# Splitting the first key expansion between two engines and starting the MoE prologue inside the attention tail

A Trainium2 kernel in raw Bass, reviewed for correctness before it was run.

## The reference

~~~python
import numpy as np
import jax
import jax.numpy as jnp
def _softmax(x, axis=-1):
    return jax.nn.softmax(x, axis=axis)
def _gelu(x):
    return jax.nn.gelu(x, approximate=True)
def _silu(x):
    return jax.nn.silu(x)
def _sigmoid(x):
    return jax.nn.sigmoid(x)
def _layernorm(x, axis=-1, eps=1e-05):
    m = jnp.mean(x, axis=axis, keepdims=True)
    v = jnp.var(x, axis=axis, keepdims=True)
    return (x - m) / jnp.sqrt(v + eps)
def _scatter_add(tgt, idx, src, axis=0):
    return tgt.at[idx].add(src)
def _segment_sum(src, seg, n):
    return jax.ops.segment_sum(src, seg, n)
kernel_name = 'mk_flamingo_gated_d1_seqx_r8_5738bb'
def setup_inputs(seed: int=0):
    np.random.seed(seed)
    _w = jnp.asarray
    def _rec_inputs():
        import jax
        import jax.numpy as jnp
        _rk = jax.random.key(seed)
        x = 7.22e-05 + 1 * jax.random.normal(jax.random.fold_in(_rk, 1), (32, 128, 128), jnp.float32)
        _lenS = 128 - jax.random.randint(jax.random.fold_in(_rk, 7), (32,), 0, max(1, 128 // 4) + 1, jnp.int32)
        _lenS2 = 77 - jax.random.randint(jax.random.fold_in(_rk, 8), (32,), 0, max(1, 77 // 4) + 1, jnp.int32)
        _ctx_1024P = jax.random.normal(jax.random.fold_in(_rk, 11), (32, 16, 128), jnp.float32)
        _ctx_1024c = jax.random.dirichlet(jax.random.fold_in(_rk, 511), 0.3 * jnp.ones((16,), jnp.float32), (32, 77))
        _ctx_1024t = jnp.einsum('bsk,bkd->bsd', _ctx_1024c, _ctx_1024P)
        _ctx_1024t = _ctx_1024t * jax.lax.rsqrt(jnp.mean(jnp.square(_ctx_1024t)) + 1e-12) * 0.953939
        ctx_1024 = 4.13588e-05 + 0.999923 * (_ctx_1024t + 0.3 * jax.random.normal(jax.random.fold_in(_rk, 611), (32, 77, 128), jnp.float32))
        _g = jax.random.normal(jax.random.fold_in(_rk, 9001), (2, 1), jnp.float32)
        _g = jnp.sign(_g) * jnp.maximum(jnp.abs(_g), 1.0) + (_g == 0) * 1.0
        g_xattn = _g[0]
        g_ffn = _g[1]
        return (x, ctx_1024, g_xattn, g_ffn)
    x, ctx_1024, g_xattn, g_ffn = _rec_inputs()
    def _L0_xattn_setup():
        import jax, jax.numpy as jnp
        import numpy as np
        D_MODEL = 128
        H = 16
        D_K = D_MODEL // H
        key = jax.random.key(seed)
        ks = jax.random.split(key, 7)
        B, S = (4, 256)
        q = jax.random.normal(ks[0], (B, S, D_MODEL), dtype=jnp.float32)
        k = jax.random.normal(ks[1], (B, S, D_MODEL), dtype=jnp.float32)
        v = jax.random.normal(ks[2], (B, S, D_MODEL), dtype=jnp.float32)
        scale = 1.0 / np.sqrt(D_MODEL)
        w_q = jax.random.normal(ks[3], (D_MODEL, D_MODEL), dtype=jnp.float32) * scale
        w_k = jax.random.normal(ks[4], (D_MODEL, D_MODEL), dtype=jnp.float32) * scale
        w_v = jax.random.normal(ks[5], (D_MODEL, D_MODEL), dtype=jnp.float32) * scale
        w_o = jax.random.normal(ks[6], (D_MODEL, D_MODEL), dtype=jnp.float32) * scale
        return {'q': q, 'k': k, 'v': v, 'w_q': w_q, 'w_k': w_k, 'w_v': w_v, 'w_o': w_o}
    _L0_xattn_all = _L0_xattn_setup()
    _L0_xattn_in = {k: v for k, v in _L0_xattn_all.items() if k in ('w_q', 'w_k', 'w_v', 'w_o')}
    del _L0_xattn_all
    def _L0_ffn_setup():
        import jax, jax.numpy as jnp
        import numpy as np
        D_MODEL = 128
        D_FF = 512
        NUM_M = 2
        E_ROUTER = 8 * NUM_M - 1
        D_FF_R = D_FF // NUM_M
        TOP_K = NUM_M * 2 - 1
        B, T = (2, 256)
        def _expert_stack(x, W1, b1, W2, b2):
            h = jax.nn.gelu(jnp.einsum('btd,edf->ebtf', x, W1) + b1[:, None, None, :], approximate=False)
            return jnp.einsum('ebtf,efd->ebtd', h, W2) + b2[:, None, None, :]
        key = jax.random.key(seed)
        ks = jax.random.split(key, 12)
        s = lambda fan_in: 1.0 / np.sqrt(fan_in)
        x = jax.random.normal(ks[0], (B, T, D_MODEL), dtype=jnp.float32)
        sW1 = jax.random.uniform(ks[1], (1, D_MODEL, D_FF), jnp.float32, -s(D_MODEL), s(D_MODEL))
        sb1 = jax.random.uniform(ks[2], (1, D_FF), jnp.float32, -s(D_MODEL), s(D_MODEL))
        sW2 = jax.random.uniform(ks[3], (1, D_FF, D_MODEL), jnp.float32, -s(D_FF), s(D_FF))
        sb2 = jax.random.uniform(ks[4], (1, D_MODEL), jnp.float32, -s(D_FF), s(D_FF))
        rW1 = jax.random.uniform(ks[5], (E_ROUTER, D_MODEL, D_FF_R), jnp.float32, -s(D_MODEL), s(D_MODEL))
        rb1 = jax.random.uniform(ks[6], (E_ROUTER, D_FF_R), jnp.float32, -s(D_MODEL), s(D_MODEL))
        rW2 = jax.random.uniform(ks[7], (E_ROUTER, D_FF_R, D_MODEL), jnp.float32, -s(D_FF_R), s(D_FF_R))
        rb2 = jax.random.uniform(ks[8], (E_ROUTER, D_MODEL), jnp.float32, -s(D_FF_R), s(D_FF_R))
        gW = jax.random.uniform(ks[9], (D_MODEL, E_ROUTER), jnp.float32, -s(D_MODEL), s(D_MODEL))
        gb = jax.random.uniform(ks[10], (E_ROUTER,), jnp.float32, -s(D_MODEL), s(D_MODEL))
        return {'x': x, 'sW1': sW1, 'sb1': sb1, 'sW2': sW2, 'sb2': sb2, 'rW1': rW1, 'rb1': rb1, 'rW2': rW2, 'rb2': rb2, 'gW': gW, 'gb': gb}
    _L0_ffn_all = _L0_ffn_setup()
    _L0_ffn_in = {k: v for k, v in _L0_ffn_all.items() if k in ('sW1', 'sb1', 'sW2', 'sb2', 'rW1', 'rb1', 'rW2', 'rb2', 'gW', 'gb')}
    del _L0_ffn_all
    return {'x': x, 'ctx_1024': ctx_1024, 'g_xattn': g_xattn, 'g_ffn': g_ffn, 'L0_xattn_w_q': _L0_xattn_in['w_q'], 'L0_xattn_w_k': _L0_xattn_in['w_k'], 'L0_xattn_w_v': _L0_xattn_in['w_v'], 'L0_xattn_w_o': _L0_xattn_in['w_o'], 'L0_ffn_sW1': _L0_ffn_in['sW1'], 'L0_ffn_sb1': _L0_ffn_in['sb1'], 'L0_ffn_sW2': _L0_ffn_in['sW2'], 'L0_ffn_sb2': _L0_ffn_in['sb2'], 'L0_ffn_rW1': _L0_ffn_in['rW1'], 'L0_ffn_rb1': _L0_ffn_in['rb1'], 'L0_ffn_rW2': _L0_ffn_in['rW2'], 'L0_ffn_rb2': _L0_ffn_in['rb2'], 'L0_ffn_gW': _L0_ffn_in['gW'], 'L0_ffn_gb': _L0_ffn_in['gb']}
def reference(x, ctx_1024, g_xattn, g_ffn, L0_xattn_w_q, L0_xattn_w_k, L0_xattn_w_v, L0_xattn_w_o, L0_ffn_sW1, L0_ffn_sb1, L0_ffn_sW2, L0_ffn_sb2, L0_ffn_rW1, L0_ffn_rb1, L0_ffn_rW2, L0_ffn_rb2, L0_ffn_gW, L0_ffn_gb):
    import jax
    import jax.numpy as jnp
    def _L0_xattn_ref(q, k, v, w_q, w_k, w_v, w_o):
        import jax, jax.numpy as jnp
        import numpy as np
        D_MODEL = 128
        H = 16
        D_K = D_MODEL // H
        B, S, _ = q.shape
        def proj(x, w):
            y = jnp.einsum('bsd,ed->bse', x, w)
            return y.reshape(B, -1, H, D_K).transpose(0, 2, 1, 3)
        query = proj(q, w_q)
        key_ = proj(k, w_k)
        value = proj(v, w_v)
        scores = jnp.einsum('bhqd,bhkd->bhqk', query, key_) / jnp.sqrt(jnp.float32(D_K))
        attn = jax.nn.softmax(scores, axis=-1)
        x = jnp.einsum('bhqk,bhkd->bhqd', attn, value)
        x = x.transpose(0, 2, 1, 3).reshape(B, S, H * D_K)
        return jnp.einsum('bsd,ed->bse', x, w_o)
    def _L0_ffn_ref(x, sW1, sb1, sW2, sb2, rW1, rb1, rW2, rb2, gW, gb):
        import jax, jax.numpy as jnp
        import numpy as np
        D_MODEL = 128
        D_FF = 512
        NUM_M = 2
        E_ROUTER = 8 * NUM_M - 1
        D_FF_R = D_FF // NUM_M
        TOP_K = NUM_M * 2 - 1
        B, T = (2, 256)
        def _expert_stack(x, W1, b1, W2, b2):
            h = jax.nn.gelu(jnp.einsum('btd,edf->ebtf', x, W1) + b1[:, None, None, :], approximate=False)
            return jnp.einsum('ebtf,efd->ebtd', h, W2) + b2[:, None, None, :]
        shared_enc = _expert_stack(x, sW1, sb1, sW2, sb2).sum(0)
        weights = jax.nn.softmax(x @ gW + gb, axis=-1)
        topv, topi = jax.lax.top_k(weights, TOP_K)
        gated = (jax.nn.one_hot(topi, E_ROUTER, dtype=weights.dtype) * topv[..., None]).sum(axis=-2)
        router_out = _expert_stack(x, rW1, rb1, rW2, rb2)
        router_enc = jnp.einsum('ebtd,bte->btd', router_out, gated)
        return shared_enc + router_enc + x
    x = x + jnp.tanh(g_xattn[0]) * _L0_xattn_ref(_layernorm(x, axis=-1), ctx_1024, ctx_1024, L0_xattn_w_q, L0_xattn_w_k, L0_xattn_w_v, L0_xattn_w_o)
    x = x + jnp.tanh(g_ffn[0]) * _L0_ffn_ref(_layernorm(x, axis=-1), L0_ffn_sW1, L0_ffn_sb1, L0_ffn_sW2, L0_ffn_sb2, L0_ffn_rW1, L0_ffn_rb1, L0_ffn_rW2, L0_ffn_rb2, L0_ffn_gW, L0_ffn_gb)
    return x
_drawn_inputs = setup_inputs
def setup_inputs(seed=0):
    import zlib
    import numpy as np
    out = dict(_drawn_inputs(seed))
    spreads = {}
    factors = {'L0_ffn_rb1': 3.745}
    for name, (base, spread) in spreads.items():
        noise = np.random.default_rng([zlib.crc32(name.encode()), seed]).standard_normal(out[name].shape)
        drawn = base * np.exp(spread * noise) if base else spread * noise
        out[name] = jnp.asarray(drawn.astype(out[name].dtype))
    for name, factor in factors.items():
        out[name] = (out[name] * factor).astype(out[name].dtype)
    return out
~~~

## The kernel before

This version passed the check below.

Parts that the change does not touch are left out, as marked.

~~~python
import math
from contextlib import ExitStack
import concourse.bass as bass
from concourse import mybir
P = 128
F32 = mybir.dt.float32
F32R = mybir.dt.float32r
ALU = mybir.AluOpType
ACT = mybir.ActivationFunctionType
AX = mybir.AxisListType
EPS = 1e-5
def flamingo_kernel(nc, x, ctxT, g_xattn, g_ffn, wqT, wkT, wvT, woT, w_chunks, b1_cols, b2_rows,
                    gW, gb, ident, head_of_row, gate_rows, rev_idx, out):
    B, S, D = x.shape
    KP = ctxT.shape[1] // B
    KV = KP - 1
    H, DK = 16, 8
    HQ = P // DK // 4
    GB = 4
    NG = B // GB
    GT = GB * S
    E = gW.shape[1]
    NCH = w_chunks.shape[2]
    CR, CS = 2, 4
    AHEAD = 3
    ROUTE = 27
    assert NCH == CS + E * CR
    SCALE = float(DK) ** -0.5
    BODY = 2 * GB
    LEAD = 3
    HG = H // HQ
    KS = 3 * HQ * DK
    HH = H // 2
    VB = HH * (P + DK) + P // 2
    NF = 4
    PIECES = ((0, None, None), (1, None, 2), (None, None, None), (None, 3, None))
    PARTS = (((0, 1, 2, 3), (), ()), ((), (), (4,)), ((5,), (6,), (7,)), ((), (), ()))
    GR = HQ * DK
    with ExitStack() as ctx:
        def sb(name, shape, dt=F32):
            return ctx.enter_context(nc.sbuf_tensor(name, shape, dt))
        def sem(name):
            return ctx.enter_context(nc.semaphore(name))
# ... lines 44 to 100 left out
        psum = ctx.enter_context(nc.psum_tensor("psum", [P, 8, 512], F32))
# ... lines 102 to 106 left out
        o_ps = [[psum[:, 6 + r, p * S:(p + 1) * S] for p in range(2)] for r in range(2)]
        passed = sem("passed")
        w_in = sem("w_in")
        x_in = sem("x_in")
        moe_in = sem("moe_in")
        zeroed = sem("zeroed")
        fill_zeroed = sem("fill_zeroed")
        tanh_done = sem("tanh_done")
        ln1_var = sem("ln1_var")
        ln1_rstd = sem("ln1_rstd")
        xn_ready = sem("xn_ready")
        front_done = sem("front_done")
        parts_out = sem("parts_out")
        xT_out = sem("xT_out")
        v_out = sem("v_out")
        front_hi = sem("front_hi")
        k_heads_ready = sem("k_heads_ready")
        v_den_ready = sem("v_den_ready")
        id_ready = sem("id_ready")
        s_done = sem("s_done")
        max_done = sem("max_done")
        mT_done = sem("mT_done")
        m_ready = sem("m_ready")
        st_done = sem("st_done")
        exp_done = sem("exp_done")
        av_done = sem("av_done")
        den_out = sem("den_out")
        rden_done = sem("rden_done")
        on_ready = sem("on_ready")
        wo_done = sem("wo_done")
# ... lines 137 to 179 left out
        def front_bank(g, j):
            return psum[:, 5 + j % 3, :] if isinstance(g, int) and g == 0 else f_ps
        def prep_bank(i, o, bank):
            return 5 if isinstance(i, int) and i * 2 + o == 0 else bank
        def below(i, o, limit):
            return not isinstance(i, int) or i * BODY + o < limit
        def walk_groups(eng, group):
# ... lines 187 to 192 left out
        def _(sp):
# ... lines 194 to 204 left out
            for dst, src in ((w_kT, wkT), (ident_sb, ident), (w_qT, wqT), (w_vT, wvT), (head_mask, head_of_row), (w_oT, woT)):
                sp.dma_start(dst[:], src).then_inc(w_in, 16)
            load_group(0, 1)
            sp.wait_ge(fill_zeroed, 2)
# ... lines 209 to 219 left out
            def load_weights(i, r):
                p = i * 4 + r
                if not isinstance(i, int) or i > 0:
                    sp.wait_ge(w_split, (i * 4 + (r - 3)) * 2)
                    sp.sem_inc(passed, 1)
                sp.dma_start(w_raw[r], w_chunks[:, :, bass.ds(p * 2, 2), :]).then_inc(w_raw_in[r], 16)
# ... lines 226 to 231 left out
            def group(i, o):
# ... lines 233 to 237 left out
                sp.wait_ge(y_out, (j + 1) * 16)
                sp.sem_inc(out_free, 1)
            sp.sem_inc(out_free, 2)
            walk_groups(sp, group)
        @block.gpsimd
        def _(pool):
            pool.memset(half_pow[:], -0.5)
            pool.memset(euler[:], math.e)
            pool.memset(max_cols[:].bitcast(F32), 0.0)
            pool.memset(probs[:], 0.0)
            pool.memset(k_stack[:], -1.0).then_inc(zeroed, 1)
            def rstd(g):
                pool.wait_ge(ln1_var, g + 1)
                nc.gpsimd.tensor_tensor(rstd1[:], var1[:], half_pow[:, 0:GB], ALU.pow).then_inc(ln1_rstd, 1)
            def expand_k(g, u):
                pool.wait_ge(parts_out, (g * 2 + 1) * HG)
                pool.sem_inc(passed, 1)
                for hh in range(HQ):
                    ins = nc.gpsimd.tensor_scalar(k_heads[:, u, :, hh, :], k_stack[:], head_mask[:, hh:hh + 1], 1.0, ALU.mult, ALU.mult)
                ins.then_inc(k_heads_ready, 1)
            def place_v(i, o):
                n = i * BODY + o
                u, b = o // GB % 2, o % GB
                pool.wait_ge(v_out, i * 2 + (o // GB + 1))
                pool.sem_inc(passed, 1)
                if o >= 2:
                    pool.wait_ge(av_done, n * 2 - 2)
                    pool.sem_inc(passed, 1)
                for p in range(2):
                    dst = v_den[0:KV, o % 2, p, p * 64:p * 64 + HH * (P + DK)].rearrange("k (h c) -> k h c", h=HH)[:, :, 0:DK]
# ... lines 268 to 271 left out
            rstd(0)
            pool.wait_ge(w_in, 6 * 16)
            expand_k(0, 0)
            pool.memset(v_den[:], 0.0).then_inc(zeroed, 1)
# ... lines 276 to 294 left out
            rstd2_of(0, slice(0, GB))
            pool.wait_ge(st_done, B * HG)
            for p in range(NCH // 2):
                if p == 4:
# ... lines 299 to 301 left out
                pool.wait_ge(w_raw_in[p % 4], (p // 4 + 1) * 16)
                nc.gpsimd.tensor_scalar(w_hi[:, :, chunks, :], w_raw[p % 4], 1.0, 1.0, ALU.mult, ALU.mult).then_inc(w_split, 1)
                pool.wait_ge(w_split, p * 2 + 1)
                nc.gpsimd.tensor_tensor(w_lo[:, :, chunks, :], w_raw[p % 4], w_hi[:, :, chunks, :].bitcast(F32), ALU.subtract).then_inc(w_split, 1)
            def group(i, o):
                j = i * 2 + o
# ... lines 308 to 313 left out
        def _(act):
            def leading(i, gi, unit):
# ... lines 316 to 319 left out
                if hg == 0:
                    act.wait_ge(front_done, g * NF + (j + 1))
                for r in (1, 0) if j == 0 else (2, 0):
                    if j == 0:
# ... lines 324 to 327 left out
            def denominators(i, o):
                n = i * BODY + o
                act.wait_ge(av_done, n * 2 + 2)
                if o >= 1:
                    act.wait_ge(rden_done, n)
                lower, upper = o_ps[o % 2]
                nc.scalar.activation(den[0:64, :], lower[64:128, :], ACT.Copy)
                nc.scalar.activation(den[64:128, :], upper[0:64, :], ACT.Copy).then_inc(den_out, 1)
            act.wait_ge(w_in, 6 * 16)
            nc.scalar.activation(ident_r[:], ident_sb[:], ACT.Copy).then_inc(id_ready, 1)
            act.wait_ge(zeroed, 1)
            for unit in range(2 * HG):
                leading(0, 0, unit)
            act.wait_ge(moe_in, 9 * 16)
            nc.scalar.activation(tanh_g[:], gates[:], ACT.Tanh).then_inc(tanh_done, 1)
            act.wait_ge(fill_zeroed, 2)
            def max_rows(i, o):
                u, b = o // GB % 2, o % GB
                act.wait_ge(mT_done, i * BODY + (o + 1))
                for g in range(HG):
                    ins = nc.scalar.activation(q_stack[KS:KS + HQ, u, g, b * S:(b + 1) * S], m_ps[g * GR:g * GR + HQ, 0:S], ACT.Copy)
                ins.then_inc(m_ready, 1)
            def x2_leading(i, o):
                act.wait_ge(x2T_done, i * 2 + (o + 1))
                nc.scalar.activation(x2_hi[:, o % 2, :], psum[:, prep_bank(i, o, 6), :], ACT.Copy).then_inc(x2_hi_ready, 1)
            def exps(i, o, g):
                n = i * BODY + o
                act.wait_ge(st_done, n * 4 + (g + 1))
                if g == 0 and o >= 2:
                    act.wait_ge(av_done, n * 2 - 2)
                nc.scalar.activation(probs[0:KV, o % 2, g * 512:(g + 1) * 512], st_ps[g % 2][0:KV, :],
                                     ACT.Exp, scale=SCALE).then_inc(exp_done, 1)
            def slot(i, o):
                parts = PARTS[o % GB] if below(i, o, B - GB) else ((), (), ())
                if o >= 2 and below(i, o, B + 2):
                    denominators(i, o - 2)
                if below(i, o, B):
                    exps(i, o, 0)
                    exps(i, o, 1)
                for unit in parts[0]:
                    leading(i, o // GB + 1, unit)
                if below(i, o, B):
                    exps(i, o, 2)
                    exps(i, o, 3)
                for unit in parts[1]:
                    leading(i, o // GB + 1, unit)
                if below(i, o + 1, B):
                    max_rows(i, o + 1)
                for unit in parts[2]:
                    leading(i, o // GB + 1, unit)
                if not below(i, o, B + 1):
                    if i * BODY + o == B + 1:
                        x2_leading(0, 0)
            max_rows(0, 0)
            walk(act, slot)
            def logits_turned_out(i, o):
                act.wait_ge(lgT_done, i * 2 + (o + 1))
                nc.scalar.activation(lgT, psum[0:E, prep_bank(i, o, 7), :], ACT.Copy).then_inc(lgT_out, 1)
            def exp_logits(i, o):
                act.wait_ge(route_step, (i * 2 + o) * ROUTE + 3)
                nc.scalar.activation(weights[:], logits[:], ACT.Exp).then_inc(soft_exp, 1)
            def gelu(i, o, c):
                m = (i * 2 + o) * NCH + c
                act.wait_ge(l1_done, m + 1)
                if c < CS:
                    dst = hid_gated[(2 * o + c) % 4]
                    if isinstance(m, int) and m < 4:
                        act.wait_ge(av_done, B * 2)
                    else:
                        act.wait_ge(h_lo_ready, m - 3)
                else:
                    dst = hid[:, c % 2, :]
                    before = (i * 2 + o) * (NCH - CS) + (c - CS - 1)
                    if not isinstance(before, int) or before > 0:
                        act.wait_ge(h_gated, before)
                nc.scalar.activation(dst, psum[:, c % 2, :], ACT.Gelu, bias=b1c[:, c:c + 1]).then_inc(gelu_done, 1)
            def leading_h(i, o, c):
                m = (i * 2 + o) * NCH + c
                if c < CS:
                    act.wait_ge(gelu_done, m + 1)
                else:
                    act.wait_ge(h_gated, (i * 2 + o) * (NCH - CS) + (c - CS + 1))
                if not isinstance(m, int) or m >= 4:
                    act.wait_ge(l2_done, m - 3)
                nc.scalar.activation(h_hi[:, (2 * o + c) % 4, :], hid_gated[(2 * o + c) % 4], ACT.Copy).then_inc(h_hi_ready, 1)
            def gates_out(i, o):
                act.wait_ge(gT_done, i * 2 + (o + 1))
                nc.scalar.activation(gatesT[0:32 + E + 1, o % 2, :], psum[0:32 + E + 1, prep_bank(i, o, 7), :], ACT.Copy).then_inc(gT_out, 1)
            def group(i, o):
                last = isinstance(i, int) and i * 2 + o == NG - 1
                for c in range(NCH):
                    if c + 1 < NCH:
                        gelu(i, o, c + 1)
                    elif not last:
                        gelu(i, o + 1, 0)
                    leading_h(i, o, c)
                    if not last:
                        if c == 3:
                            x2_leading(i, o + 1)
                        if c == 7:
                            logits_turned_out(i, o + 1)
                        if c == 33:
                            gates_out(i, o + 1)
                    if isinstance(i, int) and i * 2 + o == 0 and c == 2:
                        gates_out(0, 0)
            logits_turned_out(0, 0)
            exp_logits(0, 0)
            gelu(0, 0, 0)
            walk_groups(act, group)
        @block.vector
        def _(dve):
            def front_copy(i, gi, j):
                g = i * 2 + gi
                ps = front_bank(g, j)
                dve.wait_ge(front_done, g * NF + (j + 1))
                if j == 1:
                    nc.vector.tensor_copy(xnT[:], ps).then_inc(xT_out, 1)
                else:
                    nc.vector.tensor_copy(v_all[0:KV, gi % 2, :], ps[0:KV, :]).then_inc(v_out, 1)
            def trailing(i, gi, unit):
                g = i * 2 + gi
                u = gi % 2
                j, hg = unit // HG * 2, unit % HG
                src = front_bank(g, j)[hg * GR:(hg + 1) * GR]
                dve.wait_ge(front_hi, g * (2 * HG) + (unit + 1))
                if j == 0:
                    ins = nc.vector.tensor_tensor(k_stack[2 * GR:3 * GR, hg, :].bitcast(F32R), src[:, 0:GB * KP],
                                                  k_stack[0:GR, hg, :], ALU.subtract)
                else:
                    ins = nc.vector.tensor_tensor(q_stack[GR:2 * GR, u, hg, :], src,
                                                  q_stack[0:GR, u, hg, :].bitcast(F32), ALU.subtract)
                ins.then_inc(parts_out, 1)
            def ln1_stats(i, gi):
                g = i * 2 + gi
# ... lines 462 to 473 left out
            def ln1_apply(i, gi):
                g = i * 2 + gi
                dve.wait_ge(ln1_rstd, g + 1)
                for b in range(GB):
                    ins = nc.vector.tensor_scalar(xn[:, b, :], x_all[:, bass.ds(g * GB + b, 1), :].rearrange("p a d -> p (a d)"),
                                                  mv1[:, b, 0:1], rstd1[:, b:b + 1], ALU.subtract, ALU.mult)
                ins.then_inc(xn_ready, 1)
            nc.vector.memset(q_stack[KS:P, :, :, :].bitcast(F32), 0.0).then_inc(fill_zeroed, 1)
            ln1_stats(0, 0)
            ln1_apply(0, 0)
            nc.vector.memset(b2[:], 0.0).then_inc(fill_zeroed, 1)
            dve.wait_ge(zeroed, 1)
            for unit in range(HG):
                trailing(0, 0, unit)
            front_copy(0, 0, 1)
            nc.vector.memset(gatesT[:].bitcast(F32), 0.0).then_inc(gates_fill, 1)
            nc.vector.memset(gate_cols[:].bitcast(F32), 0.0).then_inc(gates_fill, 1)
            dve.wait_ge(gates_fill, 2)
            nc.vector.memset(gate_cols[:, :, :, E:E + 1].bitcast(F32), 1.0).then_inc(gates_fill, 1)
            for unit in range(HG, 2 * HG):
                trailing(0, 0, unit)
            front_copy(0, 0, 3)
            ln1_stats(0, 1)
            def maxima(i, o, g):
                n = i * BODY + o
                if o >= 2 and g == 0:
                    dve.wait_ge(mT_done, n - 1)
                dve.wait_ge(s_done, n * 4 + (g + 1))
                nc.vector.tensor_reduce(max_cols[:, o % 2, g * GR:g * GR + HQ],
                                        s_ps[g % 2][:, 0:HQ * KP].rearrange("q (h k) -> q h k", h=HQ), AX.X, ALU.max).then_inc(max_done, 1)
            def tile(n):
                return x_all[:, bass.ds(n, 1), :].rearrange("p a d -> p (a d)")
            def residual(i, o):
                n = i * BODY + o
                dve.wait_ge(wo_done, n + 1)
                nc.vector.scalar_tensor_tensor(tile(n), y_ps, tanh_g[:, 0:1], tile(n), ALU.mult, ALU.add).then_inc(x1_done, 1)
            def residual_stats(i, o):
                n = i * BODY + o
# ... lines 512 to 514 left out
            def invert(i, o):
                dve.wait_ge(den_out, i * BODY + (o + 1))
                nc.vector.reciprocal(r_den[:], den[:]).then_inc(rden_done, 1)
            def normalise(i, o):
# ... lines 519 to 523 left out
                nc.vector.tensor_tensor(onT[0:64, o % 2, :], lower[0:64, :], r_den[0:64, :], ALU.mult)
                nc.vector.tensor_tensor(onT[64:128, o % 2, :], upper[64:128, :], r_den[64:128, :], ALU.mult).then_inc(on_ready, 1)
            for g in range(HG):
                maxima(0, 0, g)
            dve.wait_ge(tanh_done, 1)
            def split_small():
                dve.wait_ge(moe_in, 9 * 16)
                nc.vector.tensor_copy(gate_pick_r[:], gate_pick[:])
                nc.vector.tensor_copy(gw_parts[:, 0, :], gw_sb[:]).then_inc(b2_split, 1)
                nc.vector.tensor_copy(b2_parts[:, 0, :], b2[:]).then_inc(b2_split, 1)
                dve.wait_ge(b2_split, 2)
                nc.vector.tensor_tensor(gw_parts[:, 1, :], gw_sb[:], gw_parts[:, 0, :].bitcast(F32), ALU.subtract).then_inc(b2_split, 1)
                nc.vector.tensor_tensor(b2_parts[:, 1, :], b2[:], b2_parts[:, 0, :].bitcast(F32), ALU.subtract).then_inc(b2_split, 1)
            def ln2_stats(k, first, end):
                dve.wait_ge(stats2_done, end)
                for n in range(first, end):
# ... lines 540 to 542 left out
                nc.vector.tensor_scalar(var2[:, first:end], mv2[:, first:end, 1:2].rearrange("p b a -> p (b a)"), EPS, None,
                                        ALU.add).then_inc(ln2_var, 1)
            def normalise_group(i, o):
                j = i * 2 + o
                if isinstance(j, int) and j < 2:
# ... lines 548 to 556 left out
                ins.then_inc(xn2_ready, 1)
            def x2_trailing(i, o):
                dve.wait_ge(x2_hi_ready, i * 2 + (o + 1))
                nc.vector.tensor_tensor(x2_lo[:, o % 2, :], psum[:, prep_bank(i, o, 6), :], x2_hi[:, o % 2, :].bitcast(F32), ALU.subtract).then_inc(x2_lo_ready, 1)
            def route(i, o, k):
                j = i * 2 + o
                if k > 0:
# ... lines 564 to 568 left out
                if k == 0:
                    dve.wait_ge(lg_done, j + 1)
                    dve.sem_inc(passed, 1)
                    ins = nc.vector.tensor_tensor(logits[:], psum[:, prep_bank(i, o, 7), 0:GB * E].rearrange("p (b e) -> p b e", b=GB),
# ... lines 573 to 608 left out
            def slot(i, o):
# ... lines 610 to 630 left out
                if coming and o % GB == 1:
                    front_copy(i, o // GB + 1, 1)
                for unit in parts[1] + parts[2]:
                    trailing(i, o // GB + 1, unit)
                if coming and o % GB == 3:
                    front_copy(i, o // GB + 1, 3)
                if o % GB == 3 and below(i, o, B - 2 * GB):
                    ln1_stats(i, o // GB + 2)
                if not below(i, o, B - 2):
                    first = i * BODY + o - (B - 2)
                    if first == 0:
                        split_small()
                        ln2_stats(0, 0, GB)
                    elif first == 1:
                        ln2_stats(1, GB, B - GB)
                        normalise_group(0, 0)
                    elif first == 3:
                        x2_trailing(0, 0)
                    elif first == 4:
                        ln2_stats(2, B - GB, B)
            walk(dve, slot)
            def gate_hidden(i, o, c):
                j = i * 2 + o
                e = (c - CS) // CR
                dve.wait_ge(gelu_done, j * NCH + (c + 1))
                if (c - CS) % CR == 0:
                    dve.wait_ge(spread_done, j * E + (e + 1))
                dve.wait_ge(h_lo_ready, j * NCH + (c - 3))
                nc.vector.tensor_tensor(hid_gated[(2 * o + c) % 4], hid[:, c % 2, :], psum[:, 2 + e % 2, :], ALU.mult).then_inc(h_gated, 1)
            def trailing_h(i, o, c):
                m = (i * 2 + o) * NCH + c
                q = (2 * o + c) % 4
                dve.wait_ge(h_hi_ready, m + 1)
                if not isinstance(m, int) or m >= 4:
                    dve.wait_ge(l2_done, m - 3)
                nc.vector.tensor_tensor(h_lo[:, q, :], hid_gated[q], h_hi[:, q, :].bitcast(F32), ALU.subtract).then_inc(h_lo_ready, 1)
            def yT_leaves(i, o):
                j = i * 2 + o
                dve.wait_ge(l2_done, (j + 1) * NCH)
                if not isinstance(j, int) or j > 0:
                    dve.wait_ge(y_turned, j)
                nc.vector.tensor_copy(yT_sb, psum[:, 4 + o % 2, :]).then_inc(yT_out, 1)
            def result(i, o):
                j = i * 2 + o
# ... lines 675 to 678 left out
                nc.vector.scalar_tensor_tensor(out_buf[:, o % 2, :], psum[:, 6, :], tanh_g[:, 1:2],
                                               x_all[:, bass.ds(j * GB, GB), :].rearrange("p a d -> p (a d)"),
                                               ALU.mult, ALU.add).then_inc(y_ready, 1)
            def group(i, o):
                first = isinstance(i, int) and i * 2 + o == 0
                last = isinstance(i, int) and i * 2 + o == NG - 1
                for c in range(NCH):
# ... lines 686 to 697 left out
                    if c == 2 and not first:
                        yT_leaves(i, o - 1)
                    if c == 14 and not first:
                        result(i, o - 1)
                    if not last:
                        if c == 9:
                            route(i, o + 1, 1)
                        if 18 <= c < 18 + (ROUTE - 3) // 2:
                            route(i, o + 1, 4 + 2 * (c - 18))
                    if first and c < 3:
                        for k in range(10 + 6 * c, min(16 + 6 * c, ROUTE)):
                            route(i, o, k)
                if last:
                    yT_leaves(i, o)
                    result(i, o)
            dve.wait_ge(gates_fill, 3)
            for k in range(10):
                route(0, 0, k)
            walk_groups(dve, group)
        @block.tensor
        def _(pe):
            def front(i, gi, j):
                g = i * 2 + gi
                u = gi % 2
                ps = front_bank(g, j)
                later = not isinstance(g, int) or g > 0
                if j == 0 and later:
                    pe.wait_ge(v_out, g)
                if j == 1 and later or j == 3:
                    pe.wait_ge(parts_out, (g * 2 + (2 if j == 3 and later else 1)) * HG)
                if j == 1:
                    pe.wait_ge(xn_ready, g + 1)
# ... lines 730 to 742 left out
            def scores(i, o, g):
# ... lines 744 to 747 left out
                if b == 0:
                    pe.wait_ge(parts_out, ((i * 2 + o // GB) * 2 + 1) * HG + (g + 1))
                if o >= 1 or g >= 2:
                    pe.wait_ge(max_done, n * 4 + (g - 1))
                rhs = k_heads[0:KS, u, g, :, b * KP:(b + 1) * KP]
                nc.tensor.matmul(s_ps[g % 2][:, 0:HQ * KP].rearrange("q (h k) -> q h k", h=HQ),
                                 q_stack[0:KS, u, g, b * S:(b + 1) * S], rhs, start=True, stop=True).then_inc(s_done, 1)
            def turn_max(i, o):
                n = i * BODY + o
                pe.wait_ge(max_done, n * 4 + 4)
                if o >= 4:
                    pe.wait_ge(x1_done, n - 3)
                nc.tensor.matmul(m_ps[:, 0:S], max_cols[:, o % 2, :], ident_r[:], start=True, stop=True).then_inc(mT_done, 1)
            def scores_t(i, o, g):
                n = i * BODY + o
# ... lines 763 to 783 left out
                    ins.then_inc(av_done, 1)
            def project(i, o):
                n = i * BODY + o
                pe.wait_ge(on_ready, n + 1)
                if below(i, o + 3, B):
                    pe.wait_ge(m_ready, n + 4)
                else:
                    pe.wait_ge(x1_done, n)
                nc.tensor.matmul(y_ps, onT[:, o % 2, :], w_oT[:], start=True, stop=True).then_inc(wo_done, 1)
            pe.wait_ge(w_in, 6 * 16)
            for j in range(NF):
                front(0, 0, j)
            for g in range(HG):
                scores(0, 0, g)
            def turn_x2(i, o):
                j = i * 2 + o
                pe.wait_ge(xn2_ready, j + 1)
                if not isinstance(j, int) or j >= 3:
                    pe.wait_ge(y_ready, j - 2)
                for b in range(GB):
                    ins = nc.tensor.transpose(psum[:, prep_bank(i, o, 6), b * S:(b + 1) * S], xn[:, b, :], ident_sb[:])
                ins.then_inc(x2T_done, 1)
            def slot(i, o):
                pieces = PIECES[o % GB] if below(i, o, B - GB) else (None, None, None)
                now, ahead, behind = below(i, o, B), below(i, o + 1, B), o >= 1 and below(i, o, B + 1)
                early, late = range(HH // 2), range(HH // 2, HH)
                if now:
                    scores_t(i, o, 0)
                    scores_t(i, o, 1)
                if ahead:
                    scores(i, o + 1, 0)
                    scores(i, o + 1, 1)
                if o >= 3:
                    project(i, o - 3)
                if pieces[0] is not None:
# ... lines 819 to 827 left out
                    scores_t(i, o, 2)
                    scores_t(i, o, 3)
                if pieces[1] is not None:
                    front(i, o // GB + 1, pieces[1])
                if behind:
                    values(i, o - 1, 1, early)
                if ahead:
                    turn_max(i, o + 1)
                if pieces[2] is not None:
                    front(i, o // GB + 1, pieces[2])
                if behind:
                    values(i, o - 1, 1, late)
                if not below(i, o, B) and i * BODY + o == B:
                    turn_x2(0, 0)
            pe.wait_ge(id_ready, 1)
            turn_max(0, 0)
            walk(pe, slot)
            def logits_turned(i, o):
                j = i * 2 + o
                pe.wait_ge(x2_lo_ready, j + 1)
                if not isinstance(j, int) or j > 0:
                    pe.wait_ge(gT_out, j)
                ps = psum[0:E, prep_bank(i, o, 7), :]
                nc.tensor.matmul(ps, gw_parts[:, 0, :], x2_hi[:, o % 2, :], start=True, stop=False)
                nc.tensor.matmul(ps, gw_parts[:, 0, :], x2_lo[:, o % 2, :], start=False, stop=False)
                nc.tensor.matmul(ps, gw_parts[:, 1, :], x2_hi[:, o % 2, :], start=False, stop=True).then_inc(lgT_done, 1)
            def turn_logits(i, o):
                pe.wait_ge(lgT_out, i * 2 + (o + 1))
                pe.sem_inc(passed, 1)
                for b in range(GB):
                    ins = nc.tensor.transpose(psum[:, prep_bank(i, o, 7), b * E:(b + 1) * E], lgT[:, b * S:(b + 1) * S], ident_sb[0:E, 0:E])
                ins.then_inc(lg_done, 1)
            def turn_gates(i, o):
                pe.wait_ge(route_step, (i * 2 + (o + 1)) * ROUTE)
                for b in range(GB):
                    ins = nc.tensor.matmul(psum[0:32 + E + 1, prep_bank(i, o, 7), b * S:(b + 1) * S], gate_cols[:, o % 2, b, :], ident_r[:],
                                           start=True, stop=True)
                ins.then_inc(gT_done, 1)
            def spread_gates(i, o, e):
                j = i * 2 + o
                if e == 0:
                    pe.wait_ge(gT_out, j + 1)
                before = j * (NCH - CS) + (e - 1) * CR
                if not isinstance(before, int) or before > 0:
                    pe.wait_ge(h_gated, before)
                nc.tensor.matmul(psum[:, 2 + e % 2, :], gate_pick_r[:, e:e + 1].broadcast_to([P, P]), gatesT[:, o % 2, :],
                                 start=True, stop=True).then_inc(spread_done, 1)
            def layer1(i, o, c):
                j = i * 2 + o
                m = j * NCH + c
                if not isinstance(m, int) or m >= 2:
                    pe.wait_ge(gelu_done, m - 1)
                if isinstance(j, int) and j == 0 and c % 2 == 0:
                    pe.wait_ge(w_split, c + 2)
                ps = psum[:, c % 2, :]
                nc.tensor.matmul(ps, w_hi[:, 0, c, :], x2_hi[:, o % 2, :], start=True, stop=False)
                nc.tensor.matmul(ps, w_hi[:, 0, c, :], x2_lo[:, o % 2, :], start=False, stop=False)
                nc.tensor.matmul(ps, w_lo[:, 0, c, :], x2_hi[:, o % 2, :], start=False, stop=True).then_inc(l1_done, 1)
            def layer2(i, o, c):
                m = (i * 2 + o) * NCH + c
                q = (2 * o + c) % 4
                pe.wait_ge(h_hi_ready, m + 1)
                pe.wait_ge(h_lo_ready, m + 1)
                ps = psum[:, 4 + o % 2, :]
                nc.tensor.matmul(ps, w_hi[:, 1, c, :], h_hi[:, q, :], start=False, stop=False, skip_group_check=True)
                nc.tensor.matmul(ps, w_hi[:, 1, c, :], h_lo[:, q, :], start=False, stop=False, skip_group_check=True)
                nc.tensor.matmul(ps, w_lo[:, 1, c, :], h_hi[:, q, :], start=False, stop=c == NCH - 1, skip_group_check=True).then_inc(l2_done, 1)
            def start_yT(i, o):
                j = i * 2 + o
                if not isinstance(j, int) or j >= 2:
                    pe.wait_ge(yT_out, j - 1)
                for k, part in enumerate((x2_hi, x2_lo)):
                    nc.tensor.matmul(psum[:, 4 + o % 2, :], ident_r[:], part[:, o % 2, :], start=k == 0, stop=False, skip_group_check=True)
            def output_biases(i, o):
                pe.wait_ge(gT_out, i * 2 + (o + 1))
                for part in range(2):
                    nc.tensor.matmul(psum[:, 4 + o % 2, :], b2_parts[:, part, :], gatesT[:, o % 2, :], start=False, stop=False, skip_group_check=True)
            def turn_yT(i, o):
                j = i * 2 + o
                pe.wait_ge(yT_out, j + 1)
                if not isinstance(j, int) or j < NG - 2:
                    pe.wait_ge(x2_lo_ready, j + 3)
                elif j == NG - 1:
                    pe.wait_ge(y_ready, j)
# ... lines 912 to 914 left out
            def group(i, o):
                first = isinstance(i, int) and i * 2 + o == 0
                last = isinstance(i, int) and i * 2 + o == NG - 1
                for c in range(NCH):
# ... lines 919 to 930 left out
                    if c == 2:
                        output_biases(i, o)
                    if c == 9 and not first:
                        turn_yT(i, o - 1)
                    if not last:
                        if c == 0:
                            turn_x2(i, o + 1)
                        if c == 4:
                            logits_turned(i, o + 1)
                        if c == 6:
                            turn_logits(i, o + 1)
                        if c == 30:
                            turn_gates(i, o + 1)
                if last:
                    turn_yT(i, o)
            pe.wait_ge(b2_split, 4)
            logits_turned(0, 0)
            for c in range(2):
                layer1(0, 0, c)
            turn_logits(0, 0)
            layer1(0, 0, 2)
            walk_groups(pe, group)
_INS = ["x", "ctxT", "g_xattn", "g_ffn", "wqT", "wkT", "wvT", "woT", "w_chunks", "b1_cols", "b2",
        "gW", "gb", "ident", "head_of_row", "gate_rows", "rev_idx"]
def kernel(**inputs):
    import numpy as np
    import concourse.bacc as bacc
    from concourse.bass_utils import run_bass_kernel_spmd
    data = {k.replace("L0_xattn_", "").replace("L0_ffn_", ""): np.asarray(v) for k, v in inputs.items()}
    ctx = data.pop("ctx_1024")
    ctx = np.concatenate([ctx, ctx[:, -1:]], axis=1)
    data["ctxT"] = ctx.transpose(2, 0, 1).reshape(ctx.shape[2], -1)
# ... lines 963 to 980 left out
    for name in _INS:
        a = np.ascontiguousarray(data[name])
        arrays[f"in_{name}"] = a
        args.append(nc.dram_tensor(f"in_{name}", a.shape, mybir.dt.from_np(a.dtype), kind="ExternalInput").ap())
    shape = data["x"].shape
    args.append(nc.dram_tensor("out_0", shape, F32, kind="ExternalOutput").ap())
# ... lines 987 to 990 left out
~~~

## The change

The change shortens two serial stretches. At the start, VectorE builds half of the first group's masked key heads while GpSimd builds the other half, and the transposed-x copy is issued first so that the query projection can begin sooner. At the end of attention, the first MoE group's transpose, hi/lo split, router logits, first two layer-1 chunks and first three routing steps move into slots B-1 to B+1, where they overlap the last value, normalise and projection work.

~~~diff
--- before.py
+++ after.py
@@ -120,8 +120,9 @@
         xT_out = sem("xT_out")
         v_out = sem("v_out")
         front_hi = sem("front_hi")
         k_heads_ready = sem("k_heads_ready")
+        k_half_ready = sem("k_half_ready")
         v_den_ready = sem("v_den_ready")
         id_ready = sem("id_ready")
         s_done = sem("s_done")
         max_done = sem("max_done")
@@ -251,9 +252,9 @@
                 nc.gpsimd.tensor_tensor(rstd1[:], var1[:], half_pow[:, 0:GB], ALU.pow).then_inc(ln1_rstd, 1)
             def expand_k(g, u):
                 pool.wait_ge(parts_out, (g * 2 + 1) * HG)
                 pool.sem_inc(passed, 1)
-                for hh in range(HQ):
+                for hh in range(HQ // 2 if isinstance(g, int) and g == 0 else HQ):
                     ins = nc.gpsimd.tensor_scalar(k_heads[:, u, :, hh, :], k_stack[:], head_mask[:, hh:hh + 1], 1.0, ALU.mult, ALU.mult)
                 ins.then_inc(k_heads_ready, 1)
             def place_v(i, o):
                 n = i * BODY + o
@@ -356,8 +357,11 @@
                 if g == 0 and o >= 2:
                     act.wait_ge(av_done, n * 2 - 2)
                 nc.scalar.activation(probs[0:KV, o % 2, g * 512:(g + 1) * 512], st_ps[g % 2][0:KV, :],
                                      ACT.Exp, scale=SCALE).then_inc(exp_done, 1)
+            def logits_turned_out(i, o):
+                act.wait_ge(lgT_done, i * 2 + (o + 1))
+                nc.scalar.activation(lgT, psum[0:E, prep_bank(i, o, 7), :], ACT.Copy).then_inc(lgT_out, 1)
             def slot(i, o):
                 parts = PARTS[o % GB] if below(i, o, B - GB) else ((), (), ())
                 if o >= 2 and below(i, o, B + 2):
                     denominators(i, o - 2)
@@ -374,16 +378,15 @@
                 if below(i, o + 1, B):
                     max_rows(i, o + 1)
                 for unit in parts[2]:
                     leading(i, o // GB + 1, unit)
-                if not below(i, o, B + 1):
-                    if i * BODY + o == B + 1:
+                if not below(i, o, B):
+                    if i * BODY + o == B:
                         x2_leading(0, 0)
+                    elif i * BODY + o == B + 1:
+                        logits_turned_out(0, 0)
             max_rows(0, 0)
             walk(act, slot)
-            def logits_turned_out(i, o):
-                act.wait_ge(lgT_done, i * 2 + (o + 1))
-                nc.scalar.activation(lgT, psum[0:E, prep_bank(i, o, 7), :], ACT.Copy).then_inc(lgT_out, 1)
             def exp_logits(i, o):
                 act.wait_ge(route_step, (i * 2 + o) * ROUTE + 3)
                 nc.scalar.activation(weights[:], logits[:], ACT.Exp).then_inc(soft_exp, 1)
             def gelu(i, o, c):
@@ -429,9 +432,8 @@
                         if c == 33:
                             gates_out(i, o + 1)
                     if isinstance(i, int) and i * 2 + o == 0 and c == 2:
                         gates_out(0, 0)
-            logits_turned_out(0, 0)
             exp_logits(0, 0)
             gelu(0, 0, 0)
             walk_groups(act, group)
         @block.vector
@@ -482,11 +484,16 @@
             ln1_stats(0, 0)
             ln1_apply(0, 0)
             nc.vector.memset(b2[:], 0.0).then_inc(fill_zeroed, 1)
             dve.wait_ge(zeroed, 1)
+            front_copy(0, 0, 1)
             for unit in range(HG):
                 trailing(0, 0, unit)
-            front_copy(0, 0, 1)
+            dve.wait_ge(parts_out, HG)
+            dve.wait_ge(w_in, 6 * 16)
+            for hh in range(HQ // 2, HQ):
+                ins = nc.vector.tensor_scalar(k_heads[:, 0, :, hh, :], k_stack[:], head_mask[:, hh:hh + 1], 1.0, ALU.mult, ALU.mult)
+            ins.then_inc(k_half_ready, 1)
             nc.vector.memset(gatesT[:].bitcast(F32), 0.0).then_inc(gates_fill, 1)
             nc.vector.memset(gate_cols[:].bitcast(F32), 0.0).then_inc(gates_fill, 1)
             dve.wait_ge(gates_fill, 2)
             nc.vector.memset(gate_cols[:, :, :, E:E + 1].bitcast(F32), 1.0).then_inc(gates_fill, 1)
@@ -641,12 +648,15 @@
                     if first == 0:
                         split_small()
                         ln2_stats(0, 0, GB)
                     elif first == 1:
+                        normalise_group(0, 0)
                         ln2_stats(1, GB, B - GB)
-                        normalise_group(0, 0)
+                    elif first == 2:
+                        x2_trailing(0, 0)
                     elif first == 3:
-                        x2_trailing(0, 0)
+                        for k in range(3):
+                            route(0, 0, k)
                     elif first == 4:
                         ln2_stats(2, B - GB, B)
             walk(dve, slot)
             def gate_hidden(i, o, c):
@@ -710,9 +720,9 @@
                 if last:
                     yT_leaves(i, o)
                     result(i, o)
             dve.wait_ge(gates_fill, 3)
-            for k in range(10):
+            for k in range(3, 10):
                 route(0, 0, k)
             walk_groups(dve, group)
         @block.tensor
         def _(pe):
@@ -792,8 +802,9 @@
                 nc.tensor.matmul(y_ps, onT[:, o % 2, :], w_oT[:], start=True, stop=True).then_inc(wo_done, 1)
             pe.wait_ge(w_in, 6 * 16)
             for j in range(NF):
                 front(0, 0, j)
+            pe.wait_ge(k_half_ready, 1)
             for g in range(HG):
                 scores(0, 0, g)
             def turn_x2(i, o):
                 j = i * 2 + o
@@ -802,8 +813,34 @@
                     pe.wait_ge(y_ready, j - 2)
                 for b in range(GB):
                     ins = nc.tensor.transpose(psum[:, prep_bank(i, o, 6), b * S:(b + 1) * S], xn[:, b, :], ident_sb[:])
                 ins.then_inc(x2T_done, 1)
+            def logits_turned(i, o):
+                j = i * 2 + o
+                pe.wait_ge(x2_lo_ready, j + 1)
+                if not isinstance(j, int) or j > 0:
+                    pe.wait_ge(gT_out, j)
+                ps = psum[0:E, prep_bank(i, o, 7), :]
+                nc.tensor.matmul(ps, gw_parts[:, 0, :], x2_hi[:, o % 2, :], start=True, stop=False)
+                nc.tensor.matmul(ps, gw_parts[:, 0, :], x2_lo[:, o % 2, :], start=False, stop=False)
+                nc.tensor.matmul(ps, gw_parts[:, 1, :], x2_hi[:, o % 2, :], start=False, stop=True).then_inc(lgT_done, 1)
+            def turn_logits(i, o):
+                pe.wait_ge(lgT_out, i * 2 + (o + 1))
+                pe.sem_inc(passed, 1)
+                for b in range(GB):
+                    ins = nc.tensor.transpose(psum[:, prep_bank(i, o, 7), b * E:(b + 1) * E], lgT[:, b * S:(b + 1) * S], ident_sb[0:E, 0:E])
+                ins.then_inc(lg_done, 1)
+            def layer1(i, o, c):
+                j = i * 2 + o
+                m = j * NCH + c
+                if not isinstance(m, int) or m >= 2:
+                    pe.wait_ge(gelu_done, m - 1)
+                if isinstance(j, int) and j == 0 and c % 2 == 0:
+                    pe.wait_ge(w_split, c + 2)
+                ps = psum[:, c % 2, :]
+                nc.tensor.matmul(ps, w_hi[:, 0, c, :], x2_hi[:, o % 2, :], start=True, stop=False)
+                nc.tensor.matmul(ps, w_hi[:, 0, c, :], x2_lo[:, o % 2, :], start=False, stop=False)
+                nc.tensor.matmul(ps, w_lo[:, 0, c, :], x2_hi[:, o % 2, :], start=False, stop=True).then_inc(l1_done, 1)
             def slot(i, o):
                 pieces = PIECES[o % GB] if below(i, o, B - GB) else (None, None, None)
                 now, ahead, behind = below(i, o, B), below(i, o + 1, B), o >= 1 and below(i, o, B + 1)
                 early, late = range(HH // 2), range(HH // 2, HH)
@@ -836,28 +873,21 @@
                 if pieces[2] is not None:
                     front(i, o // GB + 1, pieces[2])
                 if behind:
                     values(i, o - 1, 1, late)
-                if not below(i, o, B) and i * BODY + o == B:
-                    turn_x2(0, 0)
+                if not below(i, o, B - 1):
+                    if i * BODY + o == B - 1:
+                        turn_x2(0, 0)
+                    elif i * BODY + o == B:
+                        pe.wait_ge(b2_split, 4)
+                        logits_turned(0, 0)
+                        for c in range(2):
+                            layer1(0, 0, c)
+                    elif i * BODY + o == B + 1:
+                        turn_logits(0, 0)
             pe.wait_ge(id_ready, 1)
             turn_max(0, 0)
             walk(pe, slot)
-            def logits_turned(i, o):
-                j = i * 2 + o
-                pe.wait_ge(x2_lo_ready, j + 1)
-                if not isinstance(j, int) or j > 0:
-                    pe.wait_ge(gT_out, j)
-                ps = psum[0:E, prep_bank(i, o, 7), :]
-                nc.tensor.matmul(ps, gw_parts[:, 0, :], x2_hi[:, o % 2, :], start=True, stop=False)
-                nc.tensor.matmul(ps, gw_parts[:, 0, :], x2_lo[:, o % 2, :], start=False, stop=False)
-                nc.tensor.matmul(ps, gw_parts[:, 1, :], x2_hi[:, o % 2, :], start=False, stop=True).then_inc(lgT_done, 1)
-            def turn_logits(i, o):
-                pe.wait_ge(lgT_out, i * 2 + (o + 1))
-                pe.sem_inc(passed, 1)
-                for b in range(GB):
-                    ins = nc.tensor.transpose(psum[:, prep_bank(i, o, 7), b * E:(b + 1) * E], lgT[:, b * S:(b + 1) * S], ident_sb[0:E, 0:E])
-                ins.then_inc(lg_done, 1)
             def turn_gates(i, o):
                 pe.wait_ge(route_step, (i * 2 + (o + 1)) * ROUTE)
                 for b in range(GB):
                     ins = nc.tensor.matmul(psum[0:32 + E + 1, prep_bank(i, o, 7), b * S:(b + 1) * S], gate_cols[:, o % 2, b, :], ident_r[:],
@@ -871,19 +901,8 @@
                 if not isinstance(before, int) or before > 0:
                     pe.wait_ge(h_gated, before)
                 nc.tensor.matmul(psum[:, 2 + e % 2, :], gate_pick_r[:, e:e + 1].broadcast_to([P, P]), gatesT[:, o % 2, :],
                                  start=True, stop=True).then_inc(spread_done, 1)
-            def layer1(i, o, c):
-                j = i * 2 + o
-                m = j * NCH + c
-                if not isinstance(m, int) or m >= 2:
-                    pe.wait_ge(gelu_done, m - 1)
-                if isinstance(j, int) and j == 0 and c % 2 == 0:
-                    pe.wait_ge(w_split, c + 2)
-                ps = psum[:, c % 2, :]
-                nc.tensor.matmul(ps, w_hi[:, 0, c, :], x2_hi[:, o % 2, :], start=True, stop=False)
-                nc.tensor.matmul(ps, w_hi[:, 0, c, :], x2_lo[:, o % 2, :], start=False, stop=False)
-                nc.tensor.matmul(ps, w_lo[:, 0, c, :], x2_hi[:, o % 2, :], start=False, stop=True).then_inc(l1_done, 1)
             def layer2(i, o, c):
                 m = (i * 2 + o) * NCH + c
                 q = (2 * o + c) % 4
                 pe.wait_ge(h_hi_ready, m + 1)
@@ -942,13 +961,8 @@
                         if c == 30:
                             turn_gates(i, o + 1)
                 if last:
                     turn_yT(i, o)
-            pe.wait_ge(b2_split, 4)
-            logits_turned(0, 0)
-            for c in range(2):
-                layer1(0, 0, c)
-            turn_logits(0, 0)
             layer1(0, 0, 2)
             walk_groups(pe, group)
 _INS = ["x", "ctxT", "g_xattn", "g_ffn", "wqT", "wkT", "wvT", "woT", "w_chunks", "b1_cols", "b2",
         "gW", "gb", "ident", "head_of_row", "gate_rows", "rev_idx"]
~~~

## The check

The check is the build for the chip, then a run in the instruction-level simulator with its race detector on. The run must end, and the outputs must be finite and agree with the reference within bounds. The ways it can end:

A. it passes
B. a data race: two accesses to the same memory (SBUF, PSUM or DRAM) that nothing orders, a PSUM bank conflict among them
C. a semaphore race: a wait that different increments can meet, or an increment or clear that is not ordered with a wait and can change what the wait sees
D. deadlock or hang: instructions wait on each other for ever, whether the build finds the cycle, the simulator stops, or the run times out
E. NaN or inf turns up in an output or on the way
F. wrong values: finite, but they differ from the reference by more than the check allows
G. a read of memory that was never written or still holds another tile's data, or an access out of bounds
H. the build refuses the kernel: no space, an operand or instruction that the hardware rules do not allow, or a check of the builder such as low-precision accumulation
I. the chip stops the program with an error

## The review, before the run

With B=32, the attention tail runs slots 30 to 34. PE issues `values` for tile 31 in slot 32, and `project` for tiles 29, 30 and 31 in slots 32, 33 and 34.

**First key expansion.**
- GpSimd writes hh 0 and 1; VectorE writes hh 2 and 3. The slices are disjoint.
- VectorE reads `k_stack` after `zeroed`, `front_hi` and its own `dve.wait_ge(parts_out, HG)`. It reads `head_mask` after `w_in` 96.
- PE waits `k_half_ready` before the first `scores`.
- Group 1 overwrites `k_stack` from ScalarE only after `front_done` 5. PE reaches that after its `k_half_ready` wait, so VectorE's read is covered.
- `front_copy(0, 0, 1)` needs `front_done` 2, which depends on `xn_ready`, not on `trailing`. There is no cycle.

**Tail chain, checked for deadlock.**
- VectorE slot 31 `normalise_group` feeds PE slot 31 `turn_x2`, then ScalarE slot 32 `x2_leading`, then VectorE slot 32 `x2_trailing`.
- PE slot 32 `logits_turned` follows, then ScalarE slot 33 `logits_turned_out`, PE slot 33 `turn_logits` and VectorE slot 33 `route` 0 to 2.
- Every step waits on work issued earlier. `layer1` needs only `w_split` 2, which GpSimd reaches well before its p == 4 step.

**Bank 5.** The last `front_copy` (slot 27) precedes `xn2_ready`. Later reuse is chained by `x2_lo_ready`, `lgT_out` and `lg_done`. Safe.

**Banks 0 and 1.** `layer1` now runs in slot 32. `turn_max` has waited for the last maxima. The last exps precede `x2_leading` on ScalarE, hence `x2_lo_ready`. Safe.

**`lgT`.** It is a view whose base is not shown. `lgT_done` follows all `values`, so an alias of `probs`, `v_den` or `q_stack` would be safe.

**Bank 4, the least trusted place.** `m_ps` and `y_ps` appear to share bank 4: the mutual waits of `turn_max` and `project` imply a shared bank, and 5, 6 and 7 are taken. `start_yT(0, 0)` writes all of `psum[:, 4 + o % 2, :]`, which is bank 4, and for j=0 it has no wait. The last reader of `y_ps` is `residual` for tile 31 on VectorE in slot 34, after `wo_done` 32.

Before the change, the order came indirectly:
1. `route(0,0,0..2)` ran after the whole VectorE walk, hence after that residual.
2. `exp_logits` waited `route_step` 3, and `gelu(0, 0, 0)` followed it on ScalarE.
3. PE's `layer1(0, 0, 2)` waited `gelu_done` 1, and `start_yT` came later on PE.

Now `route` 0 to 2 sits at `first == 3`, slot 33, before the slot 34 residual. `route_step` 3 no longer implies that residual.

The waits PE still passes before `start_yT` do not replace it:
- `gelu_done` 1 and 2 rest on `l1_done`, `av_done` 64 and `route_step` 3.
- `w_split` 4 rests on GpSimd, which needs `ln2_var` 1 from slot 30, `st_done` and `w_raw_in`.
- `project(31)` waits `x1_done` 31, which is the residual of tile 30.
- `layer2` waits `h_lo_ready`, which would order it, but `start_yT` must be issued before `layer2`'s matmuls.

No visible line waits `x1_done` 32 on PE. By latency the residual probably ends first, since the Exp and the Gelu stand between, but nothing orders the two. The PSUM page of the Trainium skill says the hardware does not arbitrate a TensorE write against a VectorE read of one bank and quadrant. A guard in the omitted head of PE's `group` loop would close this.

**Other checks.** Swapping `normalise_group(0, 0)` with `ln2_stats(1, ...)` touches disjoint `mv2` and `var2` ranges. `gb` is covered by the `moe_in` wait in `split_small`. The arithmetic is unchanged.

Chances: A 0.24, B 0.62, C 0.02, D 0.05, E 0.01, F 0.02, G 0.02, H 0.01, I 0.01.

Forecast: B.

## The result

The version failed with a data race.

~~~text
PsumBankConflict: PSUM bank conflict (core 0): PE WRITE(psum) and the earlier DVE READ(psum) both use PSUM bank 4, partitions 0-31, and nothing orders them: the earlier instruction is DVE instruction #521 and engine PE is only synchronized with DVE instructions through #520. Two engines may not access one 2048-byte PSUM bank within the same 32-partition quadrant at the same time, reads included and whether or not their bytes overlap (here partitions 0-127 on DVE and 0-127 on PE): the bank is one single-ported RAM per partition and the hardware does not arbitrate. On trn2 the NEFF runs to completion and NRT reports TRAINIUM_NC_ERROR_TYPE_PSUM_COLLISION (NRT_EXEC_COMPLETED_WITH_ERR, code 1004), a colliding read can return corrupted data and a colliding Activation or DVE write is mostly dropped; measured for every pairing of a PE write, an Activation read or write and a DVE read or write in one block, clean across quadrants and across banks. Order the two with a semaphore wait, or put them on different banks. (neuron-cc's scheduler fences such pairs, in a pass concourse does not run; Tile serializes the accesses to each PSUM bank.)
Prior Instruction I-3135 : DVE TensorScalarPtr wait:S[wo_done]>=32 out=[dt.float32@x_all_set+3968:[[4096, 128], [1, 128]]] in=[dt.float32@psum_set+2048:[[4096, 128], [1, 128]], dt.float32@tanh_g_set:[[2, 128], [1, 1]], dt.float32@x_all_set+3968:[[4096, 128], [1, 128]]] op0=AluOpType.mult reverse0=False op1=AluOpType.add reverse1=False apply_transpose=False is_tensor_scalar_addr=False is_scalar_tensor_tensor=True is_tensor_tensor_scan=False negate_second_output=False  update:S[x1_done]++1
Current Instruction I-6010 :  PE Matmult out=[dt.float32@psum_set+2048:[[4096, 128], [1, 512]]] in=[dt.float32r@x2_hi_set:[[1024, 128], [1, 512]], dt.float32r@ident_r_set:[[128, 128], [1, 128]]] start_tensor_calc=True stop_tensor_calc=False tile_size=(128, 128) tile_position=(0, 0) 
~~~

## The repair

A later version passed the same check. Against the failing version:

~~~diff
--- before.py
+++ after.py
@@ -957,18 +957,19 @@
                         if c == 4:
                             logits_turned(i, o + 1)
                         if c == 6:
                             turn_logits(i, o + 1)
                         if c == 30:
                             turn_gates(i, o + 1)
                 if last:
                     turn_yT(i, o)
             layer1(0, 0, 2)
+            pe.wait_ge(x1_done, B)
             walk_groups(pe, group)
 _INS = ["x", "ctxT", "g_xattn", "g_ffn", "wqT", "wkT", "wvT", "woT", "w_chunks", "b1_cols", "b2",
         "gW", "gb", "ident", "head_of_row", "gate_rows", "rev_idx"]
 def kernel(**inputs):
     import numpy as np
     import concourse.bacc as bacc
     from concourse.bass_utils import run_bass_kernel_spmd
     data = {k.replace("L0_xattn_", "").replace("L0_ffn_", ""): np.asarray(v) for k, v in inputs.items()}
     ctx = data.pop("ctx_1024")
~~~

## Why

**The two instructions.** The earlier one waits `S[wo_done]>=32` and writes `x_all_set+3968`. Each tile takes 128 columns, and 3968 / 128 = 31, so this is `residual` for tile 31, the last of B=32. It reads `y_ps` at `psum_set+2048`. A bank holds 512 fp32 columns, so 2048 is the start of bank 4.

The later one is a matmul of `ident_r` with `x2_hi`. It has `start_tensor_calc=True` and writes 512 columns from the same offset. That is the first matmul of `start_yT`, whose output is `psum[:, 4 + o % 2, :]`. For j >= 2 `start_yT` waits `yT_out`, which VectorE raises only after its walk, and the first bank-4 user is j=0. For j=0 the function has no wait of its own, so the matmul is group 0's.

**Why the order held before.** Nothing named it. In the old version `route(0, 0, 0)` to `route(0, 0, 2)` ran after `walk(dve, slot)`, so after every residual. The chain then ran as follows:
1. The third route step raised `route_step` to 3.
2. `exp_logits` on ScalarE waited for `route_step` 3, and `gelu(0, 0, 0)` followed it and raised `gelu_done`.
3. `layer1(0, 0, 2)` on TensorE has m=2, so it waited `gelu_done` 1.
4. `start_yT` came later on TensorE.

**Why it no longer holds.** The change moves those three steps to `elif first == 3:`, which is slot 33. The residual of tile 31 needs `wo_done` 32. TensorE raises that in `project(i, o - 3)` at slot 34. `route_step` 3 is therefore reached without that residual.

The other TensorE wait that comes close is in `project` for tile 31. It takes the `else` branch, `pe.wait_ge(x1_done, n)` with n=31, and so covers the residuals of tiles 0 to 30 only. The tool agrees that tile 31's residual is not covered: TensorE is synchronised with VectorE through #520, and the residual is #521. What #520 is cannot be settled here, because the head of VectorE's `slot` is left out.

**The repair.** One line removes the fault: `pe.wait_ge(x1_done, B)`, placed after `layer1(0, 0, 2)` and before `walk_groups(pe, group)`. Each `residual` raises `x1_done` once, so the value 32 means that tile 31's read of `y_ps` has finished. Every matmul of the group loop, `start_yT` included, comes after this wait. This is a real ordering of the read before the write, so it cures the fault and does not merely silence the checker.

It cannot close a cycle through `wo_done`. `project` for tile 31 stands earlier on TensorE, inside the walk, and the residual waits for that instruction.

**What has nothing to do with it.** The repair diff has no other line. The split key expansion with `k_half_ready`, the earlier `turn_x2`, `logits_turned` and `layer1`, and the swap of `normalise_group` with `ln2_stats` all stay as they were in the version that passes. The early route steps stay too: moving them removed an accidental order, and the new wait replaces it.

**Not settled.** How far apart in time the two instructions fell in the failing run is not shown. Placing the wait directly before the first `start_yT`, or moving the route steps back after the walk, should also restore the order (not run).

## On a chip

It could do harm: the PSUM page of the Trainium skill says a TensorE write and a VectorE read of one bank and quadrant are not arbitrated, that the run then ends with status 1004, and that the colliding read mostly returns wrong data. A matmul that ran even earlier would also overwrite `y_ps` before the residual read it, as the code shows. Whether the two would meet on a chip depends on timing and was not run; ScalarE's Exp and Gelu lie between the third route step and the matmul.

## The review in hindsight

The review forecast B and named the exact pair: `residual` for tile 31 against `start_yT(0, 0)` on bank 4.

The deciding step was to ask what the old order rested on, and to find that "`route_step` 3 no longer implies that residual." It followed that chain through `exp_logits`, `gelu` and `layer1(0, 0, 2)`. It then tested the TensorE waits that might replace the lost order, including the one in `project` for tile 31, whose `x1_done` count stops at 31.

The bank of `y_ps` was not printed. The review inferred it from the mutual waits of `turn_max` and `project`, and the tool's offset of 2048 confirms bank 4. It left open that a guard might stand in the omitted head of TensorE's `group` loop; the run shows that none ordered the pair.

## What to carry to other kernels

When an instruction that raises a semaphore moves earlier on its engine, list everything that used to stand before it there. Each of those may have been ordered only through that semaphore. For every PSUM bank that changes its user between phases, find the waits that cover the last access of each other engine in the old phase, and check that their counts include the last tile: here the highest `x1_done` wait shown on TensorE was 31, and `start_yT` needed 32. An explicit wait on the last reader's own semaphore, on the new user's engine and before its first access, does not rest on where other work stands; check that the new user stays behind it when code is moved.
